# A change to a kernel

A Trainium2 kernel in raw Bass. Each change is traced through the code before it is run; then its result is given, and at the end why.

## The inputs

From the reference program:

~~~python
kernel_name = 'mk_decoder_preln_d4_seqx_r8_66ca7a'
~~~

The reference program's inputs, by name, type and shape:

~~~text
x: float32 [1, 1024, 128]
ctx_1024: float32 [1, 6404, 128]
mask_SxS_bc0: bool [1024, 1024]
mask_BxSxS2_if1: int32 [1, 1024, 6404]
mask_BxS2_bk0: bool [1, 6404]
mask_BxS2_if0: int32 [1, 6404]
L0_attn_Wq: float32 [128, 128]
L0_attn_Wk: float32 [32, 128]
L0_attn_Wv: float32 [32, 128]
L0_attn_Wp: float32 [128, 128]
L0_attn_q_gain: float32 [16]
L0_xattn_Wq: float32 [128, 128]
L0_xattn_Wk: float32 [128, 128]
L0_xattn_Wv: float32 [128, 128]
L0_xattn_hist_W: float32 [128, 256]
L0_xattn_hist_b: float32 [256]
L0_xattn_hist_ln_g: float32 [256]
L0_xattn_hist_ln_b: float32 [256]
L0_xattn_ctx_W1: float32 [256, 64]
L0_xattn_ctx_b1: float32 [64]
L0_xattn_ctx_W2: float32 [64, 1]
L0_xattn_ctx_b2: float32 [1]
L0_xattn_kg_W1: float32 [256, 128]
L0_xattn_kg_b1: float32 [128]
L0_xattn_kg_ln_g: float32 [128]
L0_xattn_kg_ln_b: float32 [128]
L0_xattn_kg_W2: float32 [128, 144]
L0_xattn_kg_b2: float32 [144]
L0_xattn_proj_W: float32 [128, 128]
L0_xattn_proj_b: float32 [128]
L0_ffn_Wg: float32 [128, 8]
L0_ffn_W1: float32 [8, 128, 256]
L0_ffn_W2: float32 [8, 256, 128]
L1_attn_time_decay: float32 [128]
L1_attn_time_first: float32 [128]
L1_attn_time_mix_k: float32 [1, 1, 128]
L1_attn_time_mix_v: float32 [1, 1, 128]
L1_attn_time_mix_r: float32 [1, 1, 128]
L1_attn_W_key: float32 [128, 128]
L1_attn_W_value: float32 [128, 128]
L1_attn_W_receptance: float32 [128, 128]
L1_attn_W_output: float32 [128, 128]
L1_xattn_Wq: float32 [128, 128]
L1_xattn_Wk: float32 [128, 128]
L1_xattn_Wv: float32 [128, 128]
L1_xattn_Wo: float32 [128, 128]
L1_xattn_bo: float32 [128]
L1_ffn_W1: float32 [128, 512]
L1_ffn_b1: float32 [512]
L1_ffn_W2: float32 [512, 128]
L1_ffn_b2: float32 [128]
L2_attn_w_qkv: float32 [384, 128]
L2_attn_w_out: float32 [128, 128]
L2_attn_b_out: float32 [128]
L2_attn_proj: float32 [8, 16, 128]
L2_xattn_q_w: float32 [128, 128]
L2_xattn_q_b: float32 [128]
L2_xattn_kv_w: float32 [128, 256]
L2_xattn_kv_b: float32 [256]
L2_xattn_proj_w: float32 [128, 128]
L2_xattn_proj_b: float32 [128]
L2_ffn_gate_w: bfloat16 [32, 128]
L2_ffn_bias: float32 [32]
L2_ffn_W1: bfloat16 [32, 128, 64]
L2_ffn_W3: bfloat16 [32, 128, 64]
L2_ffn_W2: bfloat16 [32, 64, 128]
L2_ffn_sw1: bfloat16 [64, 128]
L2_ffn_sw3: bfloat16 [64, 128]
L2_ffn_sw2: bfloat16 [128, 64]
L3_attn_Wq: float32 [4, 128, 128]
L3_attn_Wk: float32 [4, 128, 128]
L3_attn_Wv: float32 [4, 128, 128]
L3_attn_Wg: float32 [4, 128, 128]
L3_attn_Wo: float32 [4, 128, 128]
L3_attn_W1: float32 [4, 128, 256]
L3_attn_W2: float32 [4, 256, 128]
L3_attn_ln_scale: float32 [128]
L3_attn_ln_bias: float32 [128]
L3_attn_gn_scale: float32 [4, 128]
L3_attn_gn_bias: float32 [4, 128]
L3_xattn_Wk: float32 [128, 128]
L3_xattn_bk: float32 [128]
L3_xattn_Wv: float32 [128, 128]
L3_xattn_bv: float32 [128]
L3_xattn_Wq: float32 [128, 128]
L3_xattn_bq: float32 [128]
L3_xattn_Woff: float32 [80, 128]
L3_xattn_boff: float32 [80]
L3_xattn_Wo: float32 [128, 128]
L3_xattn_bo: float32 [128]
L3_ffn_W1: float32 [8, 128, 512]
L3_ffn_b1: float32 [8, 512]
L3_ffn_W2: float32 [8, 512, 128]
L3_ffn_b2: float32 [8, 128]
~~~

## The kernel

This version passes the check below. Parts that the changes do not touch are left out, as marked.

~~~python
from contextlib import ExitStack
import concourse.bass as bass
from concourse import mybir
P = 128
T = 1024
NT = T // P
D = 128
H = 16
HD = D // H
S = 6404
KT = (S + P - 1) // P
SP = KT * P
BANK = 512
# ... lines 14 to 28 left out
    def step(self, ins):
        ins.then_inc(self.sem, 1)
        self.n += 1
        self.eng.wait_ge(self.sem, self.base + self.n)
# ... lines 33 to 42 left out
    def sb(self, name, shape, dt=F32):
        return self.ctx.enter_context(self.nc.sbuf_tensor(self.unique(name), shape, dt))
# ... lines 45 to 68 left out
    def sb(self, name, shape, dt=F32):
        return self.ctx.enter_context(self.nc.sbuf_tensor(name, shape, dt))
# ... lines 71 to 75 left out
def setup(k, need):
# ... lines 77 to 81 left out
    with Stage(nc) as s:
# ... lines 83 to 111 left out
        def _(dve):
            nc.vector.memset(k.ones[:], 1.0).then_inc(zeroed, 1)
            dve.wait_ge(loaded, 16 * n_loads)
            nc.vector.tensor_copy(k.ident16[:], k.ident[:]).then_inc(zeroed, 1)
# ... lines 116 to 139 left out
        both = s.sb("both", [P, NT, 2])
# ... lines 141 to 690 left out
            before = g.sb("before", [P, P])
# ... lines 692 to 1060 left out
def cross(k, q, out, mask8=None, maskT=None):
# ... lines 1062 to 1074 left out
    with Stage(nc) as s:
# ... lines 1076 to 1154 left out
        def _(pe):
# ... lines 1156 to 1173 left out
            def queries(e):
# ... lines 1175 to 1177 left out
                for t in range(NT):
                    last = nc.tensor.transpose(ring(e)[:, 0:BANK].bitcast(BF16)[:, t * P:(t + 1) * P],
                                               qstack[:, p % 2, t].rearrange("p a r -> p (a r)"), k.ident16[:])
                last.then_inc(ring_filled, 1)
            def shifted(e):
# ... lines 1183 to 1186 left out
                for m in range(4):
                    last = nc.tensor.transpose(ring(e)[:, 0:BANK].bitcast(BF16)[:, m * P:(m + 1) * P],
                                               qstack[:, p % 2, 4 * b + m].rearrange("p a r -> p (a r)"), k.ident16[:])
# ... lines 1190 to 1382 left out
def mask_turned(k, mask8, maskT):
    nc = k.nc
    groups = [(t, range(a, min(a + 4, KT))) for t in range(NT) for a in range(0, KT, 4)]
    with Stage(nc) as s:
# ... lines 1387 to 1395 left out
        def _(pe):
            for i, (t, cs) in enumerate(groups):
                if i >= NBANK:
                    pe.wait_ge(odd_kept if i % 2 else even_kept, i // 2 - NBANK // 2 + 1)
                for j, c in enumerate(cs):
                    last = nc.tensor.matmul(k.ps[:, i % NBANK, j * P:(j + 1) * P], mask8[:, t, c * P:(c + 1) * P], k.ident16[:],
# ... lines 1402 to 1474 left out
def causal_attend(k, q, keys, values, later, out):
# ... lines 1476 to 1487 left out
    with Stage(nc) as s:
# ... lines 1489 to 1555 left out
        def _(pe):
            def turned(e, stack, first, last):
                for m, t in enumerate(range(first, last)):
                    done = nc.tensor.transpose(ring(e)[:, 0:BANK].bitcast(BF16)[:, m * P:(m + 1) * P],
                                               stack(t).rearrange("p a r -> p (a r)"), k.ident16[:])
# ... lines 1561 to 2581 left out
LAYERS, RH, RW, RF = 4, 8, 16, 256
# ... lines 2583 to 2588 left out
def last_tallies():
    by_pe, by_act, by_dve = Tally(), Tally(), Tally()
    for kind, n in last_steps():
        if kind == "chain":
            by_dve.add("var", n)
            by_act.add("dev", n)
            for i in range(LAYERS):
# ... lines 2596 to 2636 left out
def hash_gates(k, gate):
    nc = k.nc
    with Stage(nc) as g:
        a = g.sb("a", [P, NT])
        b = g.sb("b", [P, NT])
        c = g.sb("c", [P, NT])
        sign = g.sb("sign", [P, NT])
        eq = g.sb("eq", [P, NT, HASHED])
        order = g.sem("order")
        block = g.block()
        @block.vector
        def _(dve):
            o = InOrder(dve, order)
            o.step(nc.vector.tensor_tensor(a[:], k.h[:, :, 0], k.h[:, :, 1], ALU.add))
            o.step(nc.vector.tensor_scalar(sign[:], a[:], 0.0, None, ALU.is_ge))
            o.step(nc.vector.tensor_scalar(sign[:], sign[:], 2.0, -1.0, ALU.mult, ALU.add))
            o.step(nc.vector.tensor_tensor(a[:], a[:], sign[:], ALU.mult))
            floor(o, nc, b, a, c)
            o.step(nc.vector.tensor_tensor(a[:], b[:], sign[:], ALU.mult))
            for first in (True, False):
                o.step(nc.vector.tensor_scalar(sign[:], a[:], 1.0 / HASHED, None, ALU.mult))
                floor(o, nc, b, sign, c)
                o.step(nc.vector.scalar_tensor_tensor(out=a[:], in0=b[:], scalar=-float(HASHED), in1=a[:], op0=ALU.mult, op1=ALU.add))
                if first:
                    o.step(nc.vector.tensor_tensor(gate[:], mid(k.iota[:, 0:HASHED], NT), bc(a[:], [P, NT, HASHED]), ALU.is_equal))
                    o.step(nc.vector.tensor_scalar(a[:], a[:], 1.0, None, ALU.add))
            o.step(nc.vector.tensor_tensor(eq[:], mid(k.iota[:, 0:HASHED], NT), bc(a[:], [P, NT, HASHED]), ALU.is_equal))
            o.step(nc.vector.tensor_tensor(gate[:], gate[:], eq[:], ALU.add))
            o.step(nc.vector.tensor_scalar(gate[:], gate[:], 0.5, None, ALU.mult))
def layers_and_samples(k, hash_loads):
    nc, dr = k.nc, k.dram
    n = "L3_xattn_"
    full, rest = S // P, S % P
    W = CHUNK * P
    by_pe, by_act, by_dve = last_tallies()
    steps = last_steps()
    lines_of = k.table_dram.rearrange("r (h c) -> (r h) c", h=H)
    with Stage(nc) as s:
        table = s.sb("table", [P, 2, NT, 8])
        within = s.sb("within", [P, RH * P])
        powers_in = s.sb("powers_in", [P, 2 * RH])
        blocks = s.sb("blocks", [P, P + 1])
        grow = s.sb("grow", [P, P])
        head_of = s.sb("head_of", [P, RH])
        ln = s.sb("ln", [P, 2])
        raw = s.sb("raw", [P, LAYERS, 4, D])
        wo = s.sb("wo", [P, LAYERS, D])
        gn = s.sb("gn", [P, 2, LAYERS, D])
        w1 = s.sb("w1", [P, LAYERS, RF])
        w2 = s.sb("w2", [P, LAYERS, RF // P, D])
        bq = s.sb("bq", [P, D])
        bq_col = s.sb("bq_col", [P, 1])
        bo = s.sb("bo", [P, D])
        boff = s.sb("boff", [P, HN])
        where = s.sb("where", [P, NT, HN])
        head_row = s.sb("head_row", [P, HN])
        mask = s.sb("mask", [P, KT], I32)
        loads = [(table[:], dr["c_rot16"]), (within[:], dr["c_within"].rearrange("p h n -> p (h n)")),
                 (powers_in[:], dr["c_powers"].rearrange("p j h -> p (j h)")),
                 (blocks[:], dr["c_blocks"]), (grow[:], dr["c_grow"]), (head_of[:], dr["c_head_of"]),
                 (ln[:, 0:1], dr["L3_attn_ln_scale"].rearrange("(p a) -> p a", a=1)),
                 (ln[:, 1:2], dr["L3_attn_ln_bias"].rearrange("(p a) -> p a", a=1)),
                 (wo[:], dr["L3_attn_Wo"].rearrange("l p d -> p l d")),
                 (gn[:, 0], dr["L3_attn_gn_scale"].partition_broadcast(P)),
                 (gn[:, 1], dr["L3_attn_gn_bias"].partition_broadcast(P)),
                 (w1[:], dr["L3_attn_W1"].rearrange("l p f -> p l f")),
                 (bq[:], row(k, n + "bq", D)), (bq_col[:], dr[n + "bq"].rearrange("(p a) -> p a", a=1)),
                 (bo[:], row(k, n + "bo", D)), (boff[:], row(k, n + "boff", HN)),
                 (where[:], dr["c_where"]), (head_row[:], dr["c_head_row"]),
                 (mask[:, 0:full], dr["mask_BxS2_if0"][0, 0:full * P].rearrange("(t p) -> p t", p=P))]
        loads += hash_loads
        loads += [(w2[:, i], dr["L3_attn_W2"][i].rearrange("(c p) d -> p c d", p=P)) for i in range(LAYERS)]
        loads += [(raw[:, :, j, :], dr["L3_attn_W" + m].rearrange("l p d -> p l d")) for j, m in enumerate("qkvg")]
        ends = (mask[0:rest, full:full + 1], dr["mask_BxS2_if0"][0, full * P:S].rearrange("(p a) -> p a", a=1))
        loaded = s.sem("loaded")
        deformable_lines(k, loads, (mask[:, full:full + 1], dr["c_one32"]), ends, loaded)
        n_loads = 16 * (len(loads) + 2)
        mean_v = s.sb("mean_v", [P, LAYERS * RH])
        turn_c = s.sb("turn_c", [P, NT, RW])
        turn_s = s.sb("turn_s", [P, NT, 2, RW // 2])
# ... lines 2717 to 2722 stand in the diff
        stats = s.sb("stats", [P, CHUNK, 6])
        both = s.sb("both", [P, CHUNK, 2])
        var = s.sb("var", [P, CHUNK])
        dev = s.sb("dev", [P, CHUNK])
        inv = s.sb("inv", [P, CHUNK])
        t1 = s.sb("t1", [P, CHUNK, 2 * D])
        t2 = s.sb("t2", [P, CHUNK, 2 * D])
        rot = s.sb("rot", [P, CHUNK, 2 * D])
        rin = s.sb("rin", [P, CHUNK, D])
        vs = s.sb("vs", [P, CHUNK, D])
        silu = s.sb("silu", [P, CHUNK, D])
        kqT = k.hT[:, 0:2 * W]
        qv = s.sb("qv", [P, 2, W])
        kvm = s.sb("kvm", [P, CHUNK, D])
        state = s.sb("state", [P, LAYERS, CHUNK + 1, D])
        scale = hb
        lift = s.sb("lift", [P, CHUNK, D])
        prod = s.sb("prod", [P, CHUNK, RH * P])
        y = s.sb("y", [P, CHUNK, D])
        sq = kvm
        red = s.sb("red", [P, CHUNK * RH])
        dev_h = s.sb("dev_h", [P, CHUNK * RH])
        yT = s.sb("yT", [P, W])
        hid = t1[:].rearrange("p t n -> p (t n)")
        qpT = s.sb("qpT", [P, W])
        qp = k.h
        room = t2[:].rearrange("p t n -> p (t n)")
        pos, a, b = (room[:, j * CHUNK * HN:(j + 1) * CHUNK * HN].rearrange("p (t m) -> p t m", t=CHUNK) for j in range(3))
        c_ = rot[:].rearrange("p t n -> p (t n)")[:, 0:CHUNK * HN].rearrange("p (t m) -> p t m", t=CHUNK)
        index = s.sb("index", [P, NT, HN], U32)
        frac = s.sb("frac", [P, 2, NT, HN])
        line = s.sb("line", [P, 4, HN, LINE])
        room = prod[:].rearrange("p t n -> p (t n)")
        near = room[:, 0:HN * 2 * HD].rearrange("p (m d) -> p m d", m=HN)
        far = room[:, HN * 2 * HD:2 * HN * 2 * HD].rearrange("p (m d) -> p m d", m=HN)
        weighted = room[:, 2 * HN * 2 * HD:HN * 5 * HD].rearrange("p (m d) -> p m d", m=HN)
        score = s.sb("score", [P, HN])
        top = s.sb("top", [P, H])
        attended = s.sb("attended", [P, D])
        attT = s.sb("attT", [P, P])
        tensor_done = s.sem("tensor_done")
        scalar_done = s.sem("scalar_done")
        vector_done = s.sem("vector_done")
        counted = s.sem("counted")
        spread = s.sem("spread")
        order = s.sem("order")
        gathered = [s.sem(f"gathered{i}") for i in range(4)]
        block = s.block()
        def slot(c, j):
            return (CHUNK * c + j) % (CHUNK + 1)
        def pair(ap):
            return ap.rearrange("p (t n) -> p t n", n=P)
        @block.gpsimd
        def _(pool):
            for t in range(NT):
                if t % CHUNK == 0:
                    pool.wait_ge(vector_done, by_dve("index", t // CHUNK))
                if t >= 4:
                    pool.wait_ge(vector_done, by_dve("used", t - 4))
                for j in range(HN):
                    nc.gpsimd.indirect_dma_start(line[:, t % 4, j, :], None, lines_of,
                                                 bass.IndirectOffsetOnAxis(ap=index[:, t, j:j + 1], axis=0)).then_inc(gathered[t % 4], 16)
        @block.tensor
        def _(pe):
            def turn_tiles(bank, src):
# ... lines 2788 to 2803 stand in the diff
                            last = nc.tensor.transpose(k.ps[:, bank, j * P:(j + 1) * P], rot[:, j, m * D:(m + 1) * D], k.ident[:])
                    last.then_inc(tensor_done, 1)
                    pe.wait_ge(vector_done, by_dve("rin", c, i))
                    pe.wait_ge(scalar_done, by_act("v", c, i))
                    for j in range(CHUNK):
                        last = nc.tensor.matmul(k.ps[:, 7, j * P:(j + 1) * P], rin[:, j, :], vs[:, j, :], start=True, stop=True)
                    last.then_inc(tensor_done, 1)
                    def scores(two):
                        for j in (2 * two, 2 * two + 1):
                            for g in range(4):
                                rows = slice(32 * g, 32 * g + 32)
                                last = nc.tensor.matmul(k.ps[:, g, 2 * P * (j % 2):2 * P * (j % 2 + 1)], kqT[rows, j * P:(j + 1) * P],
                                                        qv[rows, :, j * P:(j + 1) * P], start=True, stop=True)
                        last.then_inc(tensor_done, 1)
                    def weigh(j):
                        acc = k.ps[:, 4, j * P:(j + 1) * P]
                        nc.tensor.matmul(acc, kqT[:, W + j * P:W + (j + 1) * P], state[:, i, slot(c, j), :], start=True, stop=False,
                                         skip_group_check=True)
                        for h in range(RH):
                            last = nc.tensor.matmul(acc[:, h * RW:(h + 1) * RW], prod[:, j, h * P:(h + 1) * P],
                                                    vs[:, j, h * RW:(h + 1) * RW], start=False, stop=True, skip_group_check=True)
                        return last
                    pe.wait_ge(scalar_done, by_act("silu", c, i))
# ... lines 2827 to 2832 stand in the diff
                    weigh(0)
                    pe.wait_ge(vector_done, by_dve("prod1", c, i))
                    scores(1)
                    weigh(1)
                    for j in (2, 3):
# ... lines 2838 to 2855 stand in the diff
                            last = nc.tensor.matmul(k.ps[:, 2, j * P:(j + 1) * P], hid[:, m * W + j * P:m * W + (j + 1) * P], w2[:, i, m, :],
                                                    start=(m == 0), stop=(m == 1))
                    last.then_inc(tensor_done, 1)
                pe.wait_ge(vector_done, by_dve("h3", c))
                turn_tiles(3, hb).then_inc(tensor_done, 1)
                pe.wait_ge(vector_done, by_dve("hT3", c))
                nc.tensor.matmul(k.ps[:, 4, 0:W], k.wT[n + "Wq"][:], hTc[:], start=True, stop=True).then_inc(tensor_done, 1)
                for j in range(CHUNK):
                    last = nc.tensor.matmul(k.ps[:, 1, j * P:(j + 1) * P], hTc[:, j * P:(j + 1) * P], k.wT[n + "Wq"][:], start=True, stop=True)
                last.then_inc(tensor_done, 1)
                pe.wait_ge(vector_done, by_dve("qpT", c))
                for j in range(CHUNK):
                    last = nc.tensor.matmul(k.ps[:, 2, j * HN:(j + 1) * HN], qpT[:, j * P:(j + 1) * P], k.wT[n + "Woff"][:], start=True, stop=True)
                last.then_inc(tensor_done, 1)
            def post(t):
                pe.wait_ge(vector_done, by_dve("sampled", t))
                nc.tensor.transpose(k.ps[:, 5, 0:P], attended[:], k.ident[:]).then_inc(tensor_done, 1)
                pe.wait_ge(vector_done, by_dve("sT", t))
                nc.tensor.matmul(k.ps[:, 5, P:2 * P], attT[:], k.wT[n + "Wo"][:], start=True, stop=True).then_inc(tensor_done, 1)
            pe.wait_ge(counted, 1)
            nc.tensor.matmul(k.ps[:, 5, 0:1], k.ones[:], few[:, 0:1], start=True, stop=True).then_inc(spread, 1)
            for kind, m in steps:
                if kind == "chain":
                    chain(m)
                else:
                    post(m)
        @block.scalar
        def _(act):
            def root(dst, src, at):
                act.wait_ge(vector_done, at)
                nc.scalar.activation(dst[:], src[:], ACT.Sqrt).then_inc(scalar_done, 1)
            def chain(c):
                root(dev, var, by_dve("var", c))
                for i in range(LAYERS):
                    root(dev, var, by_dve("var1", c, i))
                    act.wait_ge(tensor_done, by_pe("sides", c, i))
                    sides = k.ps[:, 2:4, :].rearrange("p b (t m d) -> p (b t) m d", t=2, m=2)
                    nc.scalar.copy(vs[:], sides[:, :, 0, :]).then_inc(scalar_done, 1)
                    nc.scalar.activation(silu[:], sides[:, :, 1, :], ACT.Silu).then_inc(scalar_done, 1)
                    act.wait_ge(tensor_done, by_pe("turns", c, i))
                    nc.scalar.copy(kqT[:, 0:W], k.ps[:, 6, :]).then_inc(scalar_done, 1)
                    root(dev_h, red, by_dve("var2", c, i))
                    root(dev, var, by_dve("var3", c, i))
                    act.wait_ge(tensor_done, by_pe("up", c, i))
                    nc.scalar.activation(hid, k.ps[:, 0:2, :].rearrange("p b n -> p (b n)"), ACT.Gelu_apprx_tanh).then_inc(scalar_done, 1)
                root(dev, var, by_dve("var4", c))
            def post(t):
                act.wait_ge(vector_done, by_dve("shifted", t))
                nc.scalar.activation(score[:], score[:], ACT.Exp).then_inc(scalar_done, 1)
            act.wait_ge(loaded, n_loads)
            for kind, m in steps:
                if kind == "chain":
                    chain(m)
                else:
                    post(m)
        @block.vector
        def _(dve):
            o = InOrder(dve, order)
            def centre(src, dst, stats, both, var, dev, inv, at, width):
                for j in range(width):
                    o.step(nc.vector.bn_stats(stats[:, j, :], src[j]))
                    o.step(nc.vector.bn_aggr(both[:, j, :], stats[:, j, :]))
                nc.vector.tensor_scalar(var[:], both[:, :, 1], 1e-5, None, ALU.add).then_inc(vector_done, 1)
                dve.wait_ge(scalar_done, at)
                o.step(nc.vector.reciprocal(inv[:], dev[:]))
                for j in range(width - 1):
                    o.step(nc.vector.tensor_scalar(dst[:, j, :], src[j], both[:, j, 0:1], inv[:, j:j + 1], ALU.subtract, ALU.mult))
                j = width - 1
                return nc.vector.tensor_scalar(dst[:, j, :], src[j], both[:, j, 0:1], inv[:, j:j + 1], ALU.subtract, ALU.mult)
            def heads(ap):
                return ap.rearrange("p t (h d) -> p t h d", d=RW)
            def members(ap, odd):
                return ap.rearrange("p t (h f two) -> p t h f two", two=2, f=RW // 2)[:, :, :, :, odd]
            def grown(c, i, j):
                return nc.vector.scalar_tensor_tensor(out=state[:, i, slot(c, j + 1), :], in0=state[:, i, slot(c, j), :],
                                                      scalar=blocks[:, P:P + 1], in1=kvm[:, j, :], op0=ALU.mult, op1=ALU.add)
            def retention(c, i):
                mine = [X[:, j, :] for j in range(CHUNK)]
                centre(mine, hb, stats, both, var, dev, inv, by_act("dev1", c, i), CHUNK).then_inc(vector_done, 1)
                dve.wait_ge(tensor_done, by_pe("hT1", c, i))
# ... lines 2936 to 2972 left out
                o.step(nc.vector.tensor_copy(y[:], pair(k.ps[:, 4, :])))
                o.step(nc.vector.tensor_tensor(sq[:], y[:], y[:], ALU.mult))
                by_head = y[:].rearrange("p t (h d) -> p (t h) d", d=RW)
                o.step(nc.vector.tensor_reduce(red[:], sq[:].rearrange("p t (h d) -> p (t h) d", d=RW), AX.X, ALU.add))
                nc.vector.tensor_scalar(red[:], red[:], 1.0 / RW, 1e-5, ALU.mult, ALU.add).then_inc(vector_done, 1)
                dve.wait_ge(scalar_done, by_act("dev2", c, i))
                o.step(nc.vector.reciprocal(red[:], dev_h[:]))
                o.step(nc.vector.tensor_tensor(by_head, by_head, bc(red[:], [P, CHUNK * RH, RW]), ALU.mult))
                o.step(nc.vector.tensor_tensor(y[:], y[:], scale[:], ALU.mult))
                nc.vector.tensor_tensor(y[:], y[:], lift[:], ALU.add).then_inc(vector_done, 1)
                dve.wait_ge(tensor_done, by_pe("yT", c, i))
                nc.vector.tensor_copy(yT[:], k.ps[:, 6, :]).then_inc(vector_done, 1)
                dve.wait_ge(tensor_done, by_pe("wo", c, i))
                o.step(nc.vector.tensor_tensor(X[:], X[:], pair(k.ps[:, 7, :]), ALU.add))
                centre(mine, hb, stats, both, var, dev, inv, by_act("dev3", c, i), CHUNK).then_inc(vector_done, 1)
                dve.wait_ge(tensor_done, by_pe("hT2", c, i))
                nc.vector.tensor_scalar(hTc[:], k.ps[:, 3, 0:W], ln[:, 0:1], ln[:, 1:2], ALU.mult, ALU.add).then_inc(vector_done, 1)
                dve.wait_ge(tensor_done, by_pe("down", c, i))
                o.step(nc.vector.tensor_tensor(X[:], X[:], pair(k.ps[:, 2, :]), ALU.add))
            def chain(c):
                ts = slice(CHUNK * c, CHUNK * c + CHUNK)
                outer = [k.x[:, CHUNK * c + j, :] for j in range(CHUNK)]
                o.step(centre(outer, X, stats, both, var, dev, inv, by_act("dev", c), CHUNK))
                for i in range(LAYERS):
                    retention(c, i)
                o.step(nc.vector.tensor_tensor(k.x[:, ts, :], k.x[:, ts, :], X[:], ALU.add))
                centre(outer, hb, stats, both, var, dev, inv, by_act("dev4", c), CHUNK).then_inc(vector_done, 1)
                dve.wait_ge(tensor_done, by_pe("hT3", c))
                nc.vector.tensor_copy(hTc[:], k.ps[:, 3, 0:W]).then_inc(vector_done, 1)
                dve.wait_ge(tensor_done, by_pe("qpT", c))
                nc.vector.tensor_scalar(qpT[:], k.ps[:, 4, 0:W], bq_col[:, 0:1], None, ALU.add).then_inc(vector_done, 1)
                dve.wait_ge(tensor_done, by_pe("qp", c))
                o.step(nc.vector.tensor_tensor(qp[:, ts, :], pair(k.ps[:, 1, 0:W]), mid(bq[:], CHUNK), ALU.add))
                dve.wait_ge(tensor_done, by_pe("off", c))
                o.step(nc.vector.tensor_tensor(pos[:], k.ps[:, 2, 0:CHUNK * HN].rearrange("p (t m) -> p t m", t=CHUNK),
                                               mid(boff[:], CHUNK), ALU.add))
                o.step(nc.vector.tensor_tensor(pos[:], pos[:], where[:, ts, :], ALU.add))
                o.step(nc.vector.tensor_scalar(a[:], pos[:], few[:, 2:3], None, ALU.mult))
                floor(o, nc, b, a, c_)
                o.step(nc.vector.scalar_tensor_tensor(out=pos[:], in0=b[:], scalar=few[:, 3:4], in1=pos[:], op0=ALU.mult, op1=ALU.add))
                o.step(nc.vector.tensor_scalar(a[:], pos[:], few[:, 1:2], 0.0, ALU.mult, ALU.is_lt))
                o.step(nc.vector.scalar_tensor_tensor(out=pos[:], in0=a[:], scalar=few[:, 1:2], in1=pos[:], op0=ALU.mult, op1=ALU.add))
                o.step(nc.vector.tensor_scalar(pos[:], pos[:], 1.0 / (S - 1), 2.0, ALU.mult, ALU.mult))
                o.step(nc.vector.tensor_scalar(pos[:], pos[:], -1.0, 1.0, ALU.add, ALU.add))
                o.step(nc.vector.tensor_scalar(pos[:], pos[:], float(S), -1.0, ALU.mult, ALU.add))
                o.step(nc.vector.tensor_scalar(pos[:], pos[:], 0.5, None, ALU.mult))
                floor(o, nc, b, pos, c_)
                o.step(nc.vector.tensor_tensor(frac[:, 1, ts, :], pos[:], b[:], ALU.subtract))
                o.step(nc.vector.tensor_scalar(b[:], b[:], -2.0, float(S), ALU.max, ALU.min))
                o.step(nc.vector.tensor_scalar(b[:], b[:], 2.0, float(H), ALU.add, ALU.mult))
                o.step(nc.vector.tensor_tensor(b[:], b[:], mid(head_row[:], CHUNK), ALU.add))
                nc.vector.tensor_copy(index[:, ts, :], b[:]).then_inc(vector_done, 1)
                o.step(nc.vector.tensor_scalar(frac[:, 0, ts, :], frac[:, 1, ts, :], -1.0, 1.0, ALU.mult, ALU.add))
            def post(t):
                dve.wait_ge(gathered[t % 4], 16 * HN * (t // 4 + 1))
                wide = [P, HN, 2 * HD]
                by_head = score[:].rearrange("p (h j) -> p h j", h=H)
                o.step(nc.vector.tensor_tensor(near[:], line[:, t % 4, :, 0:2 * HD], bc(frac[:, 0, t, :], wide), ALU.mult))
                nc.vector.tensor_tensor(far[:], line[:, t % 4, :, 2 * HD:LINE], bc(frac[:, 1, t, :], wide), ALU.mult).then_inc(vector_done, 1)
                dve.wait_ge(vector_done, by_dve("used", t))
                o.step(nc.vector.tensor_tensor(near[:], near[:], far[:], ALU.add))
                q = qp[:, t, :].rearrange("p (h d) -> p h d", h=H).unsqueeze(2).to_broadcast([P, H, NEAR, HD])
                o.step(nc.vector.tensor_tensor(weighted[:].rearrange("p (h j) d -> p h j d", h=H),
                                               near[:, :, 0:HD].rearrange("p (h j) d -> p h j d", h=H), q, ALU.mult))
                o.step(nc.vector.tensor_reduce(score[:], weighted[:], AX.X, ALU.add))
                o.step(nc.vector.tensor_scalar(score[:], score[:], 0.5 * HD ** -0.5, None, ALU.mult))
                o.step(nc.vector.tensor_reduce(top[:], by_head, AX.X, ALU.max))
                nc.vector.tensor_tensor(by_head, by_head, bc(top[:], [P, H, NEAR]), ALU.subtract).then_inc(vector_done, 1)
                dve.wait_ge(scalar_done, by_act("exp", t))
                o.step(nc.vector.tensor_reduce(top[:], by_head, AX.X, ALU.add))
                o.step(nc.vector.reciprocal(top[:], top[:]))
                o.step(nc.vector.tensor_scalar(top[:], top[:], 0.5, None, ALU.mult))
                o.step(nc.vector.tensor_tensor(by_head, by_head, bc(top[:], [P, H, NEAR]), ALU.mult))
                o.step(nc.vector.tensor_tensor(weighted[:], near[:, :, HD:2 * HD], bc(score[:], [P, HN, HD]), ALU.mult))
                nc.vector.tensor_reduce(attended[:].rearrange("p (h d) -> p h d", h=H),
                                        weighted[:].rearrange("p (h j) d -> p h d j", h=H), AX.X, ALU.add).then_inc(vector_done, 1)
                dve.wait_ge(tensor_done, by_pe("sT", t))
                nc.vector.tensor_copy(attT[:], k.ps[:, 5, 0:P]).then_inc(vector_done, 1)
                mine = k.x[:, t, :]
                dve.wait_ge(tensor_done, by_pe("ao", t))
# ... lines 3053 to 3058 stand in the diff
            by_head_v = raw[:, :, 2, :].rearrange("p l (h d) -> p l h d", d=RW)
            o.step(nc.vector.tensor_reduce(mean_v[:].rearrange("p (l h) -> p l h", l=LAYERS), by_head_v, AX.X, ALU.add))
            o.step(nc.vector.tensor_scalar(mean_v[:], mean_v[:], 1.0 / RW, None, ALU.mult))
            o.step(nc.vector.tensor_tensor(by_head_v, by_head_v,
                                           bc(mean_v[:].rearrange("p (l h) -> p l h", l=LAYERS), [P, LAYERS, RH, RW]), ALU.subtract))
            by_two = turn_c[:].rearrange("p t (f two) -> p t f two", two=2)
            o.step(nc.vector.tensor_copy(by_two, bc(table[:, 0], [P, NT, RW // 2, 2])))
            o.step(nc.vector.tensor_scalar(turn_s[:, :, 0, :], table[:, 1], -1.0, None, ALU.mult))
            o.step(nc.vector.tensor_copy(turn_s[:, :, 1, :], table[:, 1]))
            o.step(nc.vector.tensor_reduce(parity[:], head_of[:].rearrange("p (g v) -> p v g", v=2), AX.X, ALU.add))
            dve.wait_ge(spread, 1)
            o.step(nc.vector.tensor_scalar(few[:, 1:2], k.ps[:, 5, 0:1], -1.0, None, ALU.add))
            o.step(nc.vector.reciprocal(few[:, 2:3], few[:, 1:2]))
            o.step(nc.vector.tensor_scalar(few[:, 3:4], few[:, 1:2], -1.0, None, ALU.mult))
            for kind, m in steps:
                if kind == "chain":
                    chain(m)
                else:
                    post(m)
def deformable_lines(k, loads, first_mask, last_mask, loaded):
    nc, dr = k.nc, k.dram
    n = "L3_xattn_"
    table = k.table_dram
    with Stage(nc) as g:
        bias = g.sb("bias", [P, 2, D])
        wkv = g.sb("wkv", [P, 2 * D])
        zero = g.sb("zero", [1, H * LINE])
        lines = g.sb("lines", [P, 3, H, 2, 2, HD])
        ctxz = g.sb("ctxz", [P, SP + P])
        load(k, [(bias[:, 0, :], row(k, n + "bk", D)), (bias[:, 1, :], row(k, n + "bv", D))])
        with Stage(nc) as f:
            ctxT = context_turned(k, f)
            with Stage(nc) as e:
                done = e.sem("done")
                block = e.block()
                @block.vector
                def _(dve):
                    nc.vector.memset(ctxz[:, 0:2], 0.0).then_inc(done, 1)
                    nc.vector.memset(ctxz[:, S + 2:SP + P], 0.0).then_inc(done, 1)
                    nc.vector.memset(zero[:], 0.0).then_inc(done, 1)
                    nc.vector.tensor_copy(wkv[:, 0:D], k.wT[n + "Wk"][:]).then_inc(done, 1)
                    nc.vector.tensor_copy(wkv[:, D:2 * D], k.wT[n + "Wv"][:]).then_inc(done, 1)
                    nc.vector.tensor_copy(ctxz[:, 2:S + 2], ctxT[:, 0:S]).then_inc(done, 1)
        with Stage(nc) as f:
            product = f.sem("product")
            line_ready = f.sem("line_ready")
            stored = [f.sem(f"stored{i}") for i in range(3)]
            block = f.block()
            @block.scalar
            def _(act):
                with nc.allow_non_contiguous_dma("a few small vectors lie by partition"):
                    act.dma_start(*first_mask).then_inc(loaded, 16)
                    for dst, src in loads:
                        act.dma_start(dst, src).then_inc(loaded, 16)
                    act.wait_ge(loaded, 16 * (len(loads) + 1))
                    act.dma_start(*last_mask).then_inc(loaded, 16)
            @block.tensor
            def _(pe):
                for t in range(KT):
                    if t >= 4:
                        pe.wait_ge(line_ready, 2 * (t - 3))
                    for nb in range(2):
                        last = nc.tensor.matmul(k.ps[:, 2 * (t % 4) + nb, 0:2 * D], ctxz[:, t * P + nb:t * P + nb + P], wkv[:],
                                                start=True, stop=True)
                    last.then_inc(product, 1)
            @block.vector
            def _(dve):
                both = bias[:].rearrange("p c (h d) -> p h c d", h=H)
                for t in range(KT):
                    dve.wait_ge(product, t + 1)
                    if t >= 3:
                        dve.wait_ge(stored[t % 3], 16 * (t // 3))
                    for nb in range(2):
                        src = k.ps[:, 2 * (t % 4) + nb, 0:2 * D].rearrange("p (c h d) -> p h c d", c=2, h=H)
                        nc.vector.tensor_tensor(lines[:, t % 3, :, nb], src, both, ALU.add).then_inc(line_ready, 1)
            @block.sync
            def _(sp):
                for t in range(KT):
                    sp.wait_ge(line_ready, 2 * t + 2)
                    sp.dma_start(table[t * P:(t + 1) * P, :],
# ... lines 3139 to 3149 left out
def build(nc, dram, out, need=SUBLAYERS):
    k = Core(nc, dram)
    Stage.names = {}
    with k.ctx:
# ... lines 3154 to 3157 left out
        k.ident16 = k.sb("ident16", [P, P], BF16)
# ... lines 3159 to 3161 left out
        k.ps = k.ctx.enter_context(nc.psum_tensor("ps", [P, NBANK, BANK], F32))
# ... lines 3163 to 3189 left out
        both = np.stack([np.cos(ang), np.sin(ang)]).astype(f)
# ... lines 3191 to 3226 left out
~~~

## The check

Each version is built for the chip and then run in the instruction-level simulator with its race detector on. The run must end, and the outputs must be finite and agree with the reference within bounds. A version can fail by a data race, a semaphore race, a deadlock, NaN or inf, wrong values, a read of memory that it has not written, or a refusal by the build. The simulator fills memory that was never written with NaN and refuses most reads of bytes that still belong to an earlier tile.

## Change 1, to the kernel above

~~~diff
--- before.py
+++ after.py
@@ -2717,6 +2717,7 @@
         parity = s.sb("parity", [P, 2])
         free = s.sb("free", [P, KT])
         few = s.sb("few", [P, 4])
+        idle = s.sb("idle", [P, BANK], BF16)
         X = s.sb("X", [P, CHUNK, D])
         hb = s.sb("hb", [P, CHUNK, D])
         hTc = s.sb("hTc", [P, W])
@@ -2788,16 +2789,23 @@
                 for j in range(CHUNK):
                     last = nc.tensor.transpose(k.ps[:, bank, j * P:(j + 1) * P], src[:, j, :], k.ident[:])
                 return last
+            def between(c, i, n):
+                if c == 0 or i >= LAYERS // 2:
+                    for _ in range(n):
+                        nc.tensor.matmul(k.ps[:, 5, :], k.ident16[:], idle[:], start=True, stop=True)
             def chain(c):
                 for i in range(LAYERS):
+                    between(c, i, 12)
                     pe.wait_ge(vector_done, by_dve("h1", c, i))
                     turn_tiles(4, hb).then_inc(tensor_done, 1)
+                    between(c, i, 2)
                     pe.wait_ge(vector_done, by_dve("hT1", c, i))
                     for m in range(2):
                         for j in range(CHUNK):
                             last = nc.tensor.matmul(k.ps[:, 2 * m + j // 2, 2 * P * (j % 2):2 * P * (j % 2 + 1)], hTc[:, j * P:(j + 1) * P],
                                                     raw[:, i, 2 * m:2 * m + 2, :].rearrange("p m d -> p (m d)"), start=True, stop=True)
                         last.then_inc(tensor_done, 1)
+                    between(c, i, 4)
                     for m, bank, made in ((0, 4, "rotq"), (1, 6, "rotk")):
                         pe.wait_ge(vector_done, by_dve(made, c, i))
                         for j in range(CHUNK):
@@ -2827,6 +2835,7 @@
                     pe.wait_ge(scalar_done, by_act("kq", c, i))
                     pe.wait_ge(vector_done, by_dve("qv", c, i))
                     scores(0)
+                    between(c, i, 6)
                     pe.wait_ge(vector_done, by_dve("qin", c, i))
                     pe.wait_ge(vector_done, by_dve("state", c, i))
                     pe.wait_ge(vector_done, by_dve("prod0", c, i))
@@ -2838,18 +2847,23 @@
                         pe.wait_ge(vector_done, by_dve(f"prod{j}", c, i))
                         last = weigh(j)
                     last.then_inc(tensor_done, 1)
+                    between(c, i, 12)
                     pe.wait_ge(vector_done, by_dve("y", c, i))
                     turn_tiles(6, y).then_inc(tensor_done, 1)
+                    between(c, i, 2)
                     pe.wait_ge(vector_done, by_dve("yT", c, i))
                     for j in range(CHUNK):
                         last = nc.tensor.matmul(k.ps[:, 7, j * P:(j + 1) * P], yT[:, j * P:(j + 1) * P], wo[:, i, :], start=True, stop=True)
                     last.then_inc(tensor_done, 1)
+                    between(c, i, 12)
                     pe.wait_ge(vector_done, by_dve("h2", c, i))
                     turn_tiles(3, hb).then_inc(tensor_done, 1)
+                    between(c, i, 2)
                     pe.wait_ge(vector_done, by_dve("hT2", c, i))
                     for m in range(2):
                         last = nc.tensor.matmul(k.ps[:, m, :], w1[:, i, m * P:(m + 1) * P], hTc[:], start=True, stop=True)
                     last.then_inc(tensor_done, 1)
+                    between(c, i, 2)
                     pe.wait_ge(scalar_done, by_act("hid", c, i))
                     for j in range(CHUNK):
                         for m in range(2):
@@ -3053,6 +3067,7 @@
                 o.step(nc.vector.tensor_tensor(mine, mine, k.ps[:, 5, P:2 * P], ALU.add))
                 o.step(nc.vector.tensor_tensor(mine, mine, bo[:], ALU.add))
             o.step(nc.vector.memset(state[:], 0.0))
+            o.step(nc.vector.memset(idle[:], 0.0))
             dve.wait_ge(loaded, n_loads)
             o.step(nc.vector.tensor_scalar(free[:], mask[:], -1.0, 1.0, ALU.mult, ALU.add))
             nc.vector.tensor_reduce(few[:, 0:1], free[:], AX.X, ALU.add).then_inc(counted, 1)
~~~

### Trace

1. Hunks in order.
   - Allocation: `idle = s.sb("idle", [P, BANK], BF16)`, 512 bf16, or 1024 bytes per partition of SBUF.
   - Tensor engine: new helper `between(c, i, n)`. It issues n matmuls of `k.ident16` by `idle` into `k.ps[:, 5, :]`, the whole of bank 5, when `c == 0 or i >= LAYERS // 2`. No increment, no wait.
   - `chain`: calls with 12 before the `h1` wait, 2 before `hT1`, 4 before the `rotq` and `rotk` loop.
   - After `scores(0)`: a call with 6.
   - After the weigh loop: calls with 12, 2, 12, 2, 2 before the `y`, `yT`, `h2`, `hT2` and `hid` waits.
   - Vector engine: `o.step(nc.vector.memset(idle[:], 0.0))` after the memset of `state`.

2. Operands of the idle matmul. The stationary operand `k.ident16` is [128, 128] BF16 and the moving operand `idle[:]` is [128, 512] BF16. The output is [128, 512] fp32, 2048 bytes per partition, exactly one bank. The Trainium skill's PSUM page allows one matmul output up to one bank and requires fp32 out, and both hold. The shapes and dtypes are legal.

3. Who writes `idle` and `k.ident16` before the first read? `ident16` is written in `setup` by `nc.vector.tensor_copy(k.ident16[:], k.ident[:])`, and earlier stages already use it for transposes. `idle` is written by the Vector memset under `o.step`, which increments `order` and then makes the Vector engine wait for that value. After it comes `nc.vector.tensor_reduce(few[:, 0:1], free[:], AX.X, ALU.add).then_inc(counted, 1)`. The Tensor engine begins with `pe.wait_ge(counted, 1)`, so memset completion precedes `counted`, which precedes every idle matmul. No unwritten byte is read.

4. Semaphore counts. The idle matmuls carry no `then_inc`, so `tensor_done` still reaches the totals that `by_pe` predicts. The added memset goes through `InOrder.step`, which raises `self.n` and waits on `self.base + self.n`, so later waits on `order` shift with it. The memset does not touch `vector_done`. The tallies stay in agreement.

5. Which other code uses bank 5? The printed lines of this stage give three uses.
   - Before the steps: `nc.tensor.matmul(k.ps[:, 5, 0:1], k.ones[:], few[:, 0:1], start=True, stop=True).then_inc(spread, 1)`, read by the Vector engine in `nc.vector.tensor_scalar(few[:, 1:2], k.ps[:, 5, 0:1], -1.0, None, ALU.add)`.
   - In `post(t)`: the transpose to `k.ps[:, 5, 0:P]`, read by `tensor_copy(attT[:], k.ps[:, 5, 0:P])`.
   - In `post(t)`: the matmul to `k.ps[:, 5, P:2 * P]`, read by `tensor_tensor(mine, mine, k.ps[:, 5, P:2 * P], ALU.add)`.

   The printed chain matmuls target banks 0 to 4, 6 and 7. Each of the three bank 5 reads needs to be ordered before the next idle write.

6. The first use, traced by hand. Tensor engine program: `pe.wait_ge(counted, 1)`, the matmul into bank 5 column 0 with `spread` += 1, then the loop over `steps`. The first step has to be `chain(0)`, since a post waits for data that a chain produces. In `chain(0)` at i = 0 the first statement is `between(c, i, 12)`. The condition `c == 0` holds, so twelve matmuls write columns 0 to 511 of bank 5. Only after them does the engine reach `pe.wait_ge(vector_done, by_dve("h1", c, i))`.

   Vector engine program after `counted`: the reduce into `mean_v`, its scaling, the subtraction on `by_head_v`, the copies into `turn_c` and `turn_s`, the reduce into `parity`, then `dve.wait_ge(spread, 1)`, then the read of `k.ps[:, 5, 0:1]`.

   Is there anything between the spread matmul and the first idle matmul that waits for that read? Between them stand only the `for kind, m in steps` loop, the call `chain(m)` and `for i in range(LAYERS)`. None waits. `spread` orders the spread matmul before the read, but gives no order between the read and a later write.

   In the version before, the first Tensor action after the spread matmul was the wait for `h1`. That increment comes after the Vector engine's stepped read of bank 5, because `centre` for layer 0 follows it in the same in-order program. The new call is placed ahead of that wait and steps outside the protection.

7. What the unordered pair does. The idle product is zero everywhere, and `start=True` overwrites. The Vector engine still has about seven stepped instructions before its read, while the Tensor engine needs only to run its queue, so the write will generally land first. `k.ps[:, 5, 0:1]` would then read as 0, `few[:, 1:2]` as -1, and the sampling positions would follow from that wrong count. If the two coincide instead, the Trainium skill's PSUM page describes a collision between two engines on one bank and quadrant, which the hardware does not arbitrate. Either way a write and a read of the same bytes are unordered on every schedule, and a race detector reports the access itself before any output is compared.

8. The posts, second and third uses. With NT = 8 and two chains (CHUNK = 4 is what the `two` pairs and the bank layout imply), chain 1 may follow posts; `last_steps` is left out. In chain 1 the idle matmuls run only at i = 2 and 3. Before i = 2 the Tensor engine has waited for `h1` of (1, 0), a Vector increment that follows in program order any post issued earlier, and the reads of bank 5 in a post are under `o.step` or followed by stepped instructions. So `post` before `chain(1)` is closed by that wait. A post after a chain writes bank 5 from the Tensor engine itself, and the PSUM page states that its matmuls complete in program order. The condition in `between` covers this case, but `c == 0` leaves the `spread` use open.

9. Accumulation groups elsewhere. `weigh` accumulates in bank 4 and the down matmul in bank 2. The idle `start=True` clears written bits only in bank 5, and no group in bank 5 spans several matmuls. The call between `scores(0)` and `weigh(0)` therefore disturbs no partial sum.

10. Space. `idle` adds 1 KiB per partition; the total cannot be formed because `CHUNK`, `LINE` and earlier allocations are left out. This stays a small residual risk of a build refusal.

11. Weighing. The one fault found is certain from the printed lines: the idle writes to `k.ps[:, 5, :]` in `between(0, 0, 12)` against the Vector read of `k.ps[:, 5, 0:1]` for `few[:, 1:2]`, with no semaphore between them. Wrong values would be its consequence, but the race is met first. The forecast is that the race detector will stop this version on PSUM bank 5.

Verdict before the run: it fails with a data race (chance of passing: 4 in 100).

### Result

The version failed with a data race.

~~~text
PsumBankConflict: PSUM bank conflict (core 0): DVE READ(ps) and the earlier PE WRITE(ps) both use PSUM bank 5, partitions 0-31, and nothing orders them: the earlier instruction is PE instruction #20957 and engine DVE is only synchronized with PE instructions through #20945.
Prior Instruction I-54004 :  PE Matmult out=[dt.float32@ps_set+2560:[[4096, 128], [1, 512]]] in=[dt.bfloat16@idle_1_set:[[512, 128], [1, 512]], dt.bfloat16@ident16_set:[[128, 128], [1, 128]]] start_tensor_calc=True stop_tensor_calc=True tile_size=(128, 128) tile_position=(0, 0) 
Current Instruction I-55481 : DVE TensorScalarPtr wait:S[spread_4]>=1 out=[dt.float32@few_1_set+1:[[4, 128], [1, 1]]] in=[dt.float32@ps_set+2560:[[4096, 128], [1, 1]], -1] op0=AluOpType.add reverse0=False op1=AluOpType.bypass reverse1=False apply_transpose=False is_tensor_scalar_addr=False is_scalar_tensor_tensor=False is_tensor_tensor_scan=False negate_second_output=False  update:S[order_31]++1
~~~

## Trying a fix

Step 6 found this: PE instruction #20957 is an idle matmul from `between(0, 0, 12)`, and DVE, synchronized only through #20945, reads `few[:, 1:2]` from bank 5. PE must wait for that read; `counted`, raised to 2 by it, leaves `by_dve` unchanged.

~~~diff
--- before.py
+++ after.py
@@ -2889,4 +2889,5 @@
             pe.wait_ge(counted, 1)
             nc.tensor.matmul(k.ps[:, 5, 0:1], k.ones[:], few[:, 0:1], start=True, stop=True).then_inc(spread, 1)
+            pe.wait_ge(counted, 2)
             for kind, m in steps:
                 if kind == "chain":
@@ -3083,5 +3084,6 @@
             o.step(nc.vector.tensor_reduce(parity[:], head_of[:].rearrange("p (g v) -> p v g", v=2), AX.X, ALU.add))
             dve.wait_ge(spread, 1)
-            o.step(nc.vector.tensor_scalar(few[:, 1:2], k.ps[:, 5, 0:1], -1.0, None, ALU.add))
+            nc.vector.tensor_scalar(few[:, 1:2], k.ps[:, 5, 0:1], -1.0, None, ALU.add).then_inc(counted, 1)
+            dve.wait_ge(counted, 2)
             o.step(nc.vector.reciprocal(few[:, 2:3], few[:, 1:2]))
             o.step(nc.vector.tensor_scalar(few[:, 3:4], few[:, 1:2], -1.0, None, ALU.mult))
~~~

Every idle matmul now follows the completed read of bank 5. The second increment of `counted` comes after the PE wait for 1, because DVE first waits for `spread`; no cycle arises. DVE waits for 2 before the reciprocal, so dropping that `order` step loses nothing. `vector_done` and `tensor_done` keep their counts. The left-out `last_steps` and a bank 5 use in left-out lines remain the small risks; the SBUF total was already accepted by the build. Chance of passing: 92 in 100.

The patched version passed the check.

The pass confirms that the read of bank 5 for `few[:, 1:2]` now stands before every idle matmul and that the counts still agree; the patched version was not run on a chip. The patch cures the fault and keeps all calls of `between`. It gives up only the overlap of the first twelve idle matmuls with the Vector engine's seven stepped instructions and its read. The forecast's remark on `last_steps` rested on left-out lines.

## Why change 1 failed

The rule is in the message ("nothing orders them") and in the Trainium skill's PSUM page: guard PSUM by bank and quadrant. Before the change the `h1` wait protected these lines, since `h1` follows the stepped read in Vector program order. A chip could be harmed: the page says that the hardware does not arbitrate a collision, and an idle write that lands before the read replaces the count by zero. That is not run.

The trace in hindsight. The forecast was right, and step 6 decided it: the result names the pair that the step named. Step 7's zero count and wrong positions are consequences, not run. Steps 8 and 10 rested on left-out code: the order from `last_steps`, the value of `CHUNK`, and the space total. The patched version's pass, with all its idle matmuls in place, shows that `idle` fits in space and that the checker raises nothing against the later uses of bank 5.

To carry over. When filler matmuls are added to a PSUM bank that another engine reads, check for each call, the first trip above all, that the reader's earlier read is ordered before the write, by a wait of the writer that is satisfied only after that read, directly or through other waits. A semaphore that orders write before read does not order the read before the next write.
